# A change to a kernel

A Trainium2 kernel in raw Bass. Each change is traced through the code before it is run; then its result is given, and at the end why.

## The inputs

The reference program's inputs, by name, type and shape:

~~~text
L0_attn_x: float32 [8, 512, 128]
L0_attn_Wq: float32 [128, 1024]
L0_attn_bq: float32 [1024]
L0_attn_Wk: float32 [128, 64]
L0_attn_bk: float32 [64]
L0_attn_Wv: float32 [128, 64]
L0_attn_bv: float32 [64]
L0_attn_Wo: float32 [1024, 128]
L0_attn_bo: float32 [128]
L0_ffn_gate_w: float32 [128, 8]
L0_ffn_gate_b: float32 [8]
L0_ffn_w1: float32 [8, 128, 128]
L0_ffn_b1: float32 [8, 128]
L0_ffn_w2: float32 [8, 128, 128]
L0_ffn_b2: float32 [8, 128]
L0_ffn_w3: float32 [8, 128, 128]
L0_ffn_b3: float32 [8, 128]
~~~

## The kernel

This version passes the check below. Parts that the changes do not touch are left out, as marked.

~~~python
from contextlib import ExitStack
import concourse.bass as bass
from concourse import mybir
F32 = mybir.dt.float32
F32R = mybir.dt.float32r
ALU = mybir.AluOpType
ACT = mybir.ActivationFunctionType
AX = mybir.AxisListType
P = 128
EPS = 1e-5
def wait(engine, semaphore, value):
    if isinstance(value, int) and value <= 0:
        return
    engine.wait_ge(semaphore, value)
def at(start, count=1):
    return slice(start, start + count) if isinstance(start, int) else bass.ds(start, count)
def macaron_kernel(nc, x, Wq, bq, Wk, bk, Wv, bv, Wo, bo, gate_w, gate_b, w1, b1, w2, b2, w3, b3, out):
    B, S, D = x.shape
    E = gate_w.shape[1]
    DK = Wk.shape[1]
    H = Wq.shape[1] // DK
    TPB = S // P
    NT = B * TPB
    NCH = H * DK // P
    SLOT = 32
    GROUPS = B // TPB
    QUADS = H // TPB
    HPQ = H // QUADS
    STEPS = HPQ * TPB
    SCALE = float(DK) ** -0.5
    assert D == P and E == 8 and DK == 64 and TPB == 4 and HPQ == 4
    with ExitStack() as ctx:
        def sb(name, shape, dt=F32):
            return ctx.enter_context(nc.sbuf_tensor(name, shape, dt))
        def bank(name):
            return ctx.enter_context(nc.psum_tensor(name, [P, 512], F32))
        def sem(name):
            return ctx.enter_context(nc.semaphore(name))
# ... lines 39 to 73 left out
        VB = t2[:, 1, :].rearrange("p (j d) -> p j d", j=TPB)
# ... lines 75 to 80 left out
        wd = nc.dram_tensor("wd", [E, B, TPB, P], F32, kind="Internal").ap()
# ... lines 82 to 84 left out
        def small(k):
            return wb1[:, 5 + k // 2, 256 * (k % 2):256 * (k % 2 + 1)].rearrange("p (t e) -> p t e", e=E)
        pt, ta, tb, oh1, oh2, wtok = (small(k) for k in range(6))
        brow = wb1[0:ROWS, 4, 0:P]
        QA = sb("QA", [P, QUADS, HPQ, S], F32R)
        QB = sb("QB", [P, QUADS, HPQ, S], F32R)
        XA = sb("XA", [P, 2, S], F32R)
        KA = sb("KA", [P, S], F32R)
        KB = sb("KB", [P, S], F32R)
# ... lines 94 to 100 left out
        rzd = nc.dram_tensor("rzd", [2, 2, 2, S], F32, kind="Internal").ap()
        OT = sb("OT_xnT", [P, NCH, S])
        PT = picksT[:, :, :, :].rearrange("p u b t -> p (u b t)").rearrange("p (n s) -> p n s", s=S)
        PD = 4
# ... lines 105 to 111 left out
        OZ = wb1
        xh = QB[:, 0:2, :, :].rearrange("p u h s -> p (u h) s")
        xl = QB[:, 2:4, :, :].rearrange("p u h s -> p (u h) s")
        def xnT(f, b):
            return PT[:, b % PD, :] if f else OT[:, b, :]
# ... lines 117 to 141 left out
        def ffn_sems(f):
            names = ("xn_done", "xn_transposed", "xnT_ready", "logits_done", "gate_chain", "logits_biased",
                     "gate_exp", "probs_ready", "probs_transposed", "picked", "picks_transposed", "indT_ready",
                     "wT_ready", "wsum_done", "wd_written", "wb_loaded", "l1_done", "l2_done", "l3_done",
                     "relu1_done", "relu2_done", "l3_bank_free", "h1_high", "h1_ready", "h2_high", "h2_ready",
                     "x_low", "VB_zeroed", "v_chain", "v_ready", "v_transposed",
                     "VB_ready", "update_done", "x_updated")
            return {n: sem(f"f{f}_{n}") for n in names}
        F = [ffn_sems(0), ffn_sems(1)]
# ... lines 151 to 154 left out
        s_khi = sem("k_high")
        s_ksw, s_vhi, s_vsw = sem("keys_switched"), sem("values_high"), sem("values_switched")
        s_qhi = sem("q_high")
        s_qdup = sem("q_high_copied")
        s_s, s_max = sem("scores_for_max"), sem("max_done")
# ... lines 160 to 172 left out
        def x0_use(b, idx):
            return X0_START + X0_PER_B * b + idx
        def x1_use(b, idx):
            return X1_PER_B * b + idx
        def x0_of_q(b, i, ch):
            if i >= 2:
                return x0_use(b, 2 * (i - 2) + ch)
            if isinstance(b, int) and b == 0:
                return 1 + 3 * i + ch
            return x0_use(b - 1, 6 + 2 * i + ch)
        def x0_bank(use):
            if isinstance(use, int) and use < X0_START:
                return (X0, X1, psP[0], psO[1], psP[1], psO[0])[use]
            return X0
        def x0_of_k(b):
            return 0 if isinstance(b, int) and b == 0 else x0_use(b - 1, 4)
        def x0_of_v(b):
            return 3 if isinstance(b, int) and b == 0 else x0_use(b - 1, 5)
        def x1_of_xt(b):
            return 0 if isinstance(b, int) and b == 0 else x1_use(b - 1, 3)
        def x1_of_mt(b, i):
            first, last = (isinstance(b, int) and b == e for e in (0, B - 1))
            if i == 0:
                return 1 if first else x1_use(b - 1, 6)
            return x1_use(b, {1: 2 if first else 0, 2: 3 if last else 4, 3: 4 if last else 5}[i])
        def x1_of_op(b):
            return x1_use(b, 5) if isinstance(b, int) and b == B - 1 else x1_use(b + 1, 1)
        def x1_of_yt(b):
            return x1_use(b, 6) if isinstance(b, int) and b == B - 1 else x1_use(b + 1, 2)
        X1_ALL = X1_PER_B * B
        LAG = 3
        def side_steps(i, n, has_prev, has_next):
            todo = []
            if i or has_prev:
                if n == 6:
                    todo.append(("reciprocals", None))
            if i < 2 or has_next:
                qb, qi = (0, i + 2) if i < 2 else (1, i - 2)
                for ch, steps in ((0, (3, 4, 5, 6, 7)), (1, (7, 8, 9, 10, 15) if i == 1 else (8, 9, 10, 11, 15))):
                    if n == steps[0]:
                        todo.append(("q", (qb, qi, ch)))
                    if n == steps[1]:
                        todo.append(("q_high", (qb, qi, ch)))
                    if n in steps[2:4]:
                        todo.append(("q_low", (qb, qi, ch, steps.index(n) - 2)))
                    if n == steps[4]:
                        todo.append(("q_copy", (qb, qi, ch)))
            if i == 1 and has_next:
                todo += {7: [("x_normal", None)], 9: [("x_turn", None)], 10: [("x_turned", None)], 11: [("x_low", None)],
                         12: [("k", None)], 13: [("k_high", None)], 14: [("k_low", None)]}.get(n, [])
            if i == 2 and has_next:
                todo += {0: [("v", None)], 1: [("v_bias", None)]}.get(n, [])
            if i < QUADS - 1 or has_next:
                for k in range(STEPS):
                    if k * 13 // STEPS == n:
                        todo.append(("max", k))
                if n == 13:
                    todo.append(("max_row", None))
            if (i or has_prev) and n in (13, 14):
                todo.append(("scale", n - 13))
            if has_prev and i == 1:
                todo += {0: [("out", 0)], 1: [("out", 1)], 2: [("out", 2)], 3: [("out", 3)],
                         4: [("y_bias", None)], 6: [("y_back", None)], 7: [("add_y", None)]}.get(n, [])
            return todo
        def before(b, i, n, steps):
            if n >= steps:
                return b, i, n - steps
            return (b, i - 1, n - steps + STEPS) if i else (b - 1, QUADS - 1, n - steps + STEPS)
# ... lines 241 to 256 left out
        PARTS = [slice(0, NT // 2), slice(NT // 2, NT), slice(0, TPB), slice(TPB, NT), slice(0, NT - TPB), slice(NT - TPB, NT)]
        def bodies(engine, body):
            body(0, False, True)
            with engine.Fori(1, B - 1) as b:
                body(b, True, True)
            body(B - 1, True, False)
        @block.sync
        def _(sp):
            def load_x(b):
                sp.dma_start(xs[:, TPB * b:TPB * (b + 1), :], x[b].rearrange("(j p) d -> p j d", p=P)).then_inc(s_x[b], 16)
# ... lines 267 to 306 left out
            def place_max_row(b, i):
                wait(sp, s_x1d, x1_of_mt(b, i) + 1)
                sp.dma_start(QB[DK:DK + 1, i, :, :].rearrange("o h (j s) -> o (h j) s", j=TPB).bitcast(F32), mT.bitcast(F32)).then_inc(s_mrow, 16)
# ... lines 310 to 323 left out
            def attention():
                sp.wait_ge(s_wl, 4)
                sp.dma_start(wos[:, :, :], Wo.rearrange("(c p) n -> p c n", p=P)).then_inc(s_wo, 16)
                place_max_row(0, 0)
                def body(b, has_prev, has_next):
                    for i in range(QUADS):
                        if i:
                            send_sums(b, i - 1)
                        elif has_prev:
                            send_sums(b - 1, QUADS - 1)
                        if i + 1 < QUADS:
                            place_max_row(b, i + 1)
                        elif has_next:
                            place_max_row(b + 1, 0)
                bodies(sp, body)
# ... lines 339 to 347 left out
        def _(pool):
# ... lines 349 to 352 left out
            def q_copy(b, i, ch):
                wait(pool, s_qhi, 2 * (QUADS * b + i) + ch + 1)
                q = QA[0:DK, i, 2 * ch:2 * ch + 2, :].bitcast(F32)
                one = ones[0:DK, 0:1].unsqueeze(2).to_broadcast([DK, 2, S])
                pool.tensor_tensor(QB[0:DK, i, 2 * ch:2 * ch + 2, :], q, one, ALU.mult).then_inc(s_qdup, 1)
            def exp_low(b, i, n):
                N = STEPS * (QUADS * b + i) + n
                pool.wait_ge(s_exp, N + 1)
                pool.tensor_tensor(Pl[:, n % PD, :], PT[:, n % PD, :], Ph[:, n % PD, :].bitcast(F32), ALU.subtract
                                   ).then_inc(s_lop, 1)
            def xa_low(b):
                wait(pool, s_x1d, x1_of_xt(b) + 1)
                pool.tensor_tensor(XA[:, 1, :], xaT, XA[:, 0, :].bitcast(F32), ALU.subtract).then_inc(s_xal, 1)
            def weight_low(k):
                if k == 3:
                    pool.wait_ge(s_wh, 1)
                else:
                    pool.wait_ge(s_whd, k + 1)
                hi, lo = (wqhi[:, :], wqlo[:, :]) if k == 3 else (
                    t[:, k, :, :].rearrange("p e o -> p (e o)") for t in (whi, wlo))
                pool.tensor_tensor(lo, wraw[k], hi.bitcast(F32), ALU.subtract).then_inc(s_wl, 1)
            def gate(f):
                s = F[f]
                for stage, arg in gate_steps(f):
                    if stage == "turn":
                        if f == 1 and arg == B - 1:
                            pool.wait_ge(s_sc, QUADS * B)
                            pads()
                        pool.wait_ge(s["xnT_ready"], arg + 1)
                        pool.tensor_tensor(xl[:, arg, :], xnT(f, arg), xh[:, arg, :].bitcast(F32), ALU.subtract
                                           ).then_inc(s["x_low"], 1)
                    elif stage == "weights":
                        weight_low(arg)
            def pads():
                pool.memset(indp[:, :, :], 0.0)
                pool.memset(wp, 0.0).then_inc(s_pads, 1)
            def experts(f):
                s = F[f]
                def split2(e, m):
                    pool.wait_ge(s["h2_high"], m + 1)
                    pool.tensor_tensor(h2l[:, e % 2, :], t2[:, e % 2, :], h2h[:, e % 2, :].bitcast(F32), ALU.subtract
                                       ).then_inc(s["h2_ready"], 1)
                def body(b):
                    for e in range(E):
                        split2(e, E * b + e)
                with pool.Fori(0, B) as b:
                    body(b)
                pool.wait_ge(s["h2_ready"], B * E)
                pool.memset(VB, 0.0).then_inc(s["VB_zeroed"], 1)
            def add_update(b):
                pool.wait_ge(s_uc, b)
                xb = xs[:, TPB * b:TPB * (b + 1), :].rearrange("p j d -> p (j d)")
                pool.tensor_tensor(xb, xb, wb1[:, b - 1, :], ALU.add).then_inc(s_u, 1)
            def attention():
                for b in range(1, TPB - 1):
                    add_update(b)
                xa_low(0)
                for b in range(TPB - 1, B):
                    add_update(b)
                for i in range(2):
                    for ch in range(2):
                        q_copy(0, i, ch)
                def body(b, has_prev, has_next):
                    for i in range(QUADS):
                        for n in range(STEPS):
                            if n % TPB != TPB - 1:
                                exp_low(b, i, n)
                            for stage, arg in side_steps(i, n, has_prev, has_next):
                                if stage == "q_copy":
                                    q_copy(b + arg[0], *arg[1:])
                                elif stage == "x_low":
                                    xa_low(b + 1)
                bodies(pool, body)
            pool.wait_ge(s_bt, 1)
            pads()
            gate(0)
            experts(0)
            weight_low(3)
            attention()
            gate(1)
            experts(1)
        @block.tensor
        def _(pe):
            pe.wait_ge(s_id, 1)
            pe.wait_ge(s_rows, 16 * 7)
            pe.transpose(psP[0][:, 0:ROWS], brow[:, :], ident[0:ROWS, 0:ROWS]).then_inc(s_bt, 1)
            def product(out, layer, e, high, low):
                pe.matmul(out, whi[:, layer, e, :], high, start=True, stop=False)
                pe.matmul(out, whi[:, layer, e, :], low, start=False, stop=False)
                return pe.matmul(out, wlo[:, layer, e, :], high, start=False, stop=True)
            def layer1(s, e, m, b):
                wait(pe, s["relu1_done"], m - 1)
                product(psS[e % 2][:, :], 0, e, xh[:, at(b), :].rearrange("p o s -> p (o s)"),
                        xl[:, at(b), :].rearrange("p o s -> p (o s)")).then_inc(s["l1_done"], 1)
            def layer2(s, e, m):
                pe.wait_ge(s["h1_ready"], m + 1)
                wait(pe, s["relu2_done"], m - 1)
                product(psP[e % 2][:, :], 1, e, h1h[:, e % 2, :], h1l[:, e % 2, :]).then_inc(s["l2_done"], 1)
            def layer3(s, e, m):
                pe.wait_ge(s["h2_ready"], m + 1)
                pe.wait_ge(s["l3_bank_free"], m + 1)
                product(psO[e % 2][:, :], 2, e, h2h[:, e % 2, :], h2l[:, e % 2, :]).then_inc(s["l3_done"], 1)
            def gate(f):
                s = F[f]
                def turn_x(b):
                    pe.wait_ge(s["xn_done"], TPB * (b + 1))
                    wait(pe, s["xnT_ready"], b - 1)
                    for j in range(TPB):
                        mm = pe.transpose(psS[b % 2][:, P * j:P * (j + 1)], xn[:, b % 2, j, :], ident[:, :])
                    mm.then_inc(s["xn_transposed"], 1)
                def logits(b):
                    if f == 0 and b == 0:
                        pe.wait_ge(s_gb, 16 * (1 + TPB))
                    pe.wait_ge(s["xnT_ready"], b + 1)
                    q = b % TPB
                    pe.matmul(psO[b // TPB][SLOT * q:SLOT * (q + 1), :], gws[:, :], xnT(f, b), start=True, stop=True
                              ).then_inc(s["logits_done"], 1)
                pending = None
                for stage, arg in gate_steps(f):
                    if stage == "turn":
                        if f == 1 and arg == 0:
                            pe.wait_ge(s_oz, H * B)
                        turn_x(arg)
                        if pending is not None:
                            logits(pending)
                        pending = arg
                    elif pending is not None and stage in ("bias", "weights", "stats", "reciprocals"):
                        logits(pending)
                        pending = None
                    if stage == "probs":
                        pe.wait_ge(s["probs_ready"], arg + 1)
                        if f == 1 and arg == 1:
                            pe.wait_ge(s_x1d, X1_ALL)
                        for j in range(TPB):
                            mm = pe.transpose(psX[arg][:, P * j:P * (j + 1)], prs[:, arg, P * j:P * (j + 1)], ident[:, :])
                        mm.then_inc(s["probs_transposed"], 1)
                    elif stage == "picks":
                        pe.wait_ge(s["picked"], arg + 1)
                        if arg == 1:
                            pe.wait_ge(s["relu2_done"], 2)
                        elif f == 0:
                            pe.wait_ge(s_bc, 1)
                        for src, bank in ((indp, psX[arg]), (wp, psP[arg])):
                            for q in range(TPB):
                                b = TPB * arg + q
                                mm = pe.transpose(bank[:, P * q:P * (q + 1)],
                                                  src[:, TPB * b:TPB * (b + 1), :].rearrange("p t e -> p (t e)"), ident[:, :])
                            mm.then_inc(s["picks_transposed"], 1)
                    elif stage == "layer1":
                        if arg == 0:
                            pe.wait_ge(s["x_low"], 1)
                            if f == 0:
                                pe.wait_ge(s_wl, 1)
                        if arg < 2:
                            pe.wait_ge(s["xnT_ready"], B - 1 + arg)
                        layer1(s, arg, arg, 0)
                    elif stage == "layer2":
                        if f == 0:
                            pe.wait_ge(s_wl, 2)
                        if arg == 0:
                            pe.wait_ge(s["wT_ready"], 1)
                        layer2(s, arg, arg)
                    elif stage == "end_weigh":
                        for n in range(STEPS - LAG, STEPS):
                            weigh(B - 1, QUADS - 1, n)
                    elif stage == "out":
                        for k in arg:
                            out_proj(B - 1, k)
                    elif stage == "y_back":
                        y_back(B - 1)
                pe.wait_ge(s["indT_ready"], 1)
                pe.matmul(psX[0][:, 0:NT * E], ones[:, :], wtok[:, :, :].rearrange("p t e -> p (t e)"), start=True, stop=True
                          ).then_inc(s["picks_transposed"], 1)
            def experts(f):
                s = F[f]
                if f == 0:
                    pe.wait_ge(s_wl, 3)
                pe.wait_ge(s["x_low"], B)
                pe.wait_ge(s["wT_ready"], GROUPS)
                def body(b, has_next):
                    for e in range(E):
                        m = E * b + e
                        if e + 4 < E or has_next:
                            layer1(s, (e + 4) % E, m + 4, b if e + 4 < E else b + 1)
                        if e + 2 < E or has_next:
                            layer2(s, (e + 2) % E, m + 2)
                        layer3(s, e, m)
                body(0, True)
                with pe.Fori(1, B - 1) as b:
                    body(b, True)
                body(B - 1, False)
            def update(f):
                s = F[f]
                pe.wait_ge(s["v_ready"], 1)
                pe.wait_ge(s["wsum_done"], 1)
                pe.transpose(psX[0][:, 0:P], vrep[:, :, :].rearrange("p j e -> p (j e)"), ident[:, :]).then_inc(s["v_transposed"], 1)
                pe.wait_ge(s["VB_ready"], 1)
                for b in range(B - 3 if f == 0 else B):
                    apply_update(f, b)
            def apply_update(f, b):
                s = F[f]
                bank = update_banks[b % len(update_banks)]
                if f == 0 and b >= len(update_banks):
                    pe.wait_ge(s["x_updated"], 1)
                    wait(pe, s_uc, b - len(update_banks))
                elif f == 1:
                    wait(pe, s["x_updated"], b + 1 - len(update_banks))
                pe.matmul(bank[:, :], indT[:, b, :], VB.rearrange("p j d -> p (j d)"), start=True, stop=True
                          ).then_inc(s["update_done"], 1)
            def x_turn(b):
                pe.wait_ge(s_axn, b + 1)
                wait(pe, s_x1d, x1_of_xt(b))
                for j in range(TPB):
                    mm = pe.transpose(X1[:, P * j:P * (j + 1)], xn[:, 0, j, :], ident[:, :])
                mm.then_inc(s_x1f, 1)
            def k_proj(b):
                wait(pe, s_x1d, x1_of_xt(b) + 1)
                wait(pe, s_x0d, x0_of_k(b))
                pe.matmul(X0[:, :], wks[:, :], xaT, start=True, stop=True).then_inc(s_x0f, 1)
            def v_proj(b):
                bank = x0_bank(x0_of_v(b))
                if bank is X0:
                    wait(pe, s_x0d, x0_of_v(b))
                for j in range(TPB):
                    mm = pe.matmul(bank[:, DK * j:DK * (j + 1)], xaT[:, P * j:P * (j + 1)], wvs[:, :], start=True, stop=True)
                mm.then_inc(s_x0f, 1)
            def q_proj(b, i, ch):
                c = 2 * i + ch
                bank = x0_bank(x0_of_q(b, i, ch))
                if bank is X0:
                    wait(pe, s_x0d, x0_of_q(b, i, ch))
                if ch == 0:
                    pe.wait_ge(s_xal, b + 1)
                cols = slice(P * c, P * (c + 1))
                pe.matmul(bank[:, :], wqhi[:, cols], XA[:, 0, :], start=True, stop=False)
                pe.matmul(bank[:, :], wqhi[:, cols], XA[:, 1, :], start=False, stop=False)
                pe.matmul(bank[:, :], wqlo[:, cols], XA[:, 0, :], start=False, stop=True).then_inc(s_x0f, 1)
            def scores_for_max(b, i, k):
                g = QUADS * b + i
                if k in (0, STEPS // 2):
                    wait(pe, s_x0d, x0_of_q(b, i, 2 * k // STEPS) + 1)
                if k == 0:
                    if i == 0:
                        pe.wait_ge(s_khi, b + 1)
                wait(pe, s_max, STEPS * g + k - 1)
                h, j = k // TPB, k % TPB
                pe.matmul(psS[k % 2][:, :], QA[:, i, h, P * j:P * (j + 1)], (KAn if i == 0 else KA)[:, :], start=True, stop=True
                          ).then_inc(s_s, 1)
            def turn_max(b, i):
                pe.wait_ge(s_max, STEPS * (QUADS * b + i + 1))
                wait(pe, s_x1d, x1_of_mt(b, i))
                pe.transpose(X1[0:STEPS, 0:P], mx[:, i % 2, :], ident[:, :]).then_inc(s_x1f, 1)
            def scores(b, i, n):
                g = QUADS * b + i
                N = STEPS * g + n
                h, t = n // TPB, n % TPB
                if n == 0:
                    pe.wait_ge(s_mrow, 16 * (g + 1))
                    pe.wait_ge(s_qdup, 2 * (g + 1))
                    if i == 0:
                        pe.wait_ge(s_ksw, b + 1)
                wait(pe, s_exp, N - 1)
                ps = psP[n % 2][:, :]
                pe.matmul(ps, KA[:, P * t:P * (t + 1)], QA[:, i, h, :], start=True, stop=False)
                pe.matmul(ps, KB[:, P * t:P * (t + 1)], QB[:, i, h, :], start=False, stop=True).then_inc(s_st, 1)
            def weigh(b, i, n):
                N = STEPS * (QUADS * b + i) + n
                h, t = n // TPB, n % TPB
                if t == 0:
                    wait(pe, s_oz, HPQ * (QUADS * b + i) + h - 1)
                if n == 0 and i == 0:
                    pe.wait_ge(s_vsw, b + 1)
                    if isinstance(b, int) and b == 0:
                        pe.wait_ge(s_x0d, X0_START)
                if t == TPB - 1:
                    wait(pe, s_lod, HPQ * (QUADS * b + i) + h + 1)
                else:
                    wait(pe, s_lop, (TPB - 1) * (HPQ * (QUADS * b + i) + h) + t + 1)
                vh, vl = (v[:, t, h % 2:h % 2 + 2, :].rearrange("p u d -> p (u d)") for v in (Vh, Vl))
                ps = psO[h % 2][:, :]
                pe.matmul(ps, vh, Ph[:, n % PD, :], start=(t == 0), stop=False)
                pe.matmul(ps, vl, Ph[:, n % PD, :], start=False, stop=False)
                pe.matmul(ps, vh, Pl[:, n % PD, :], start=False, stop=(t == TPB - 1)).then_inc(s_pv, 1)
            def out_proj(b, k):
                if k == 0:
                    wait(pe, s_x1d, x1_of_op(b))
                    pe.wait_ge(s_wo, 16)
                pe.wait_ge(s_sc, QUADS * b + k + 1)
                for c in (2 * k, 2 * k + 1):
                    mm = pe.matmul(X1[:, :], wos[:, c, :], OT[:, c, :], start=(c == 0), stop=(c == NCH - 1))
                if c == NCH - 1:
                    mm.then_inc(s_x1f, 1)
            def y_back(b):
                wait(pe, s_x1d, x1_of_yt(b))
                for j in range(TPB):
                    mm = pe.transpose(X1[:, P * j:P * (j + 1)], yT[:, P * j:P * (j + 1)], ident[:, :])
                mm.then_inc(s_x1f, 1)
            def attention():
                pe.wait_ge(s_wa, 16 * 4)
                x_turn(0)
                apply_update(0, B - 3)
                apply_update(0, B - 2)
                k_proj(0)
                apply_update(0, B - 1)
                pe.wait_ge(s_wl, 4)
                q_proj(0, 0, 0)
                pe.wait_ge(s_uc, B - 1)
                q_proj(0, 0, 1)
                for k in range(STEPS):
                    scores_for_max(0, 0, k)
                    if k == 1:
                        q_proj(0, 1, 0)
                    elif k == 3:
                        v_proj(0)
                    elif k == 5:
                        q_proj(0, 1, 1)
                turn_max(0, 0)
                def body(b, has_prev, has_next):
                    for i in range(QUADS):
                        for n in range(STEPS):
                            late = before(b, i, n, LAG) if n >= LAG or i or has_prev else None
                            if late and n == 0:
                                weigh(*late)
                            scores(b, i, n)
                            if n and ("max_row", None) in side_steps(i, n - 1, has_prev, has_next):
                                turn_max(*((b, i + 1) if i + 1 < QUADS else (b + 1, 0)))
                            for stage, arg in side_steps(i, n, has_prev, has_next):
                                nb, ni = (b, i + 1) if i + 1 < QUADS else (b + 1, 0)
                                if stage == "out":
                                    out_proj(b - 1, arg)
                                elif stage == "y_back":
                                    y_back(b - 1)
                                elif stage == "q":
                                    q_proj(b + arg[0], arg[1], arg[2])
                                elif stage == "x_turn":
                                    x_turn(b + 1)
                                elif stage == "k":
                                    k_proj(b + 1)
                                elif stage == "v":
                                    v_proj(b + 1)
                                elif stage == "max":
                                    scores_for_max(nb, ni, arg)
                            if late and n:
                                weigh(*late)
                bodies(pe, body)
            gate(0)
            experts(0)
            update(0)
            attention()
            gate(1)
            experts(1)
            update(1)
        @block.scalar
        def _(act):
            def relu1(s, e, m):
                act.wait_ge(s["l1_done"], m + 1)
                wait(act, s["h1_ready"], m - 1)
                act.activation(t1[:, e % 2, :], psS[e % 2][:, :], ACT.Relu, bias=bcol[:, R_B1 + e:R_B1 + e + 1]
                               ).then_inc(s["relu1_done"], 1)
            def relu2(s, e, m):
                act.wait_ge(s["l2_done"], m + 1)
                wait(act, s["h2_ready"], m - 1)
                act.activation(t2[:, e % 2, :], psP[e % 2][:, :], ACT.Relu, bias=bcol[:, R_B2 + e:R_B2 + e + 1]
                               ).then_inc(s["relu2_done"], 1)
                wait(act, s["l3_done"], m - 1)
                act.wait_ge(s["relu2_done"], m + 1)
                act.copy(h2h[:, e % 2, :], t2[:, e % 2, :]).then_inc(s["h2_high"], 1)
            def wq_high():
                act.copy(wqhi[:, :], wraw[3]).then_inc(s_wh, 1)
            def root(k):
                act.wait_ge(s_var, k + 1)
                act.activation(std[:, PARTS[k]], var[:, PARTS[k]], ACT.Sqrt).then_inc(s_std, 1)
            def gate(f):
                s = F[f]
                for stage, arg in gate_steps(f):
                    if stage == "turn":
                        act.wait_ge(s["xn_transposed"], arg + 1)
                        if f == 1:
                            wait(act, s["x_low"], arg - PD + 1)
                            wait(act, s["logits_done"], arg - PD + 1)
                        act.copy(xh[:, arg, :], psS[arg % 2][:, :])
                        act.copy(xnT(f, arg), psS[arg % 2][:, :]).then_inc(s["xnT_ready"], 1)
                    elif stage == "picks":
                        if f == 0:
                            act.wait_ge(s_wl, 2)
                        else:
                            act.wait_ge(s["x_low"], B - 1 + arg)
                        act.wait_ge(s["picks_transposed"], 2 * arg + 2)
                        act.copy(wT[:, TPB * arg:TPB * (arg + 1), :].rearrange("p b t -> p (b t)"), psP[arg][:, :]
                                 ).then_inc(s["wT_ready"], 1)
                    elif stage == "layer1":
                        if arg == 0:
                            act.wait_ge(s["xn_transposed"], B)
                        relu1(s, arg, arg)
                    elif stage == "layer2":
                        if f == 0 and arg == 0:
                            act.wait_ge(s_wl, 3)
                        relu2(s, arg, arg)
                    elif stage == "root":
                        root(arg)
                        if f == 0 and arg == 0:
                            act.wait_ge(s_bt, 1)
                            act.copy(bcol[:, :], psP[0][:, 0:ROWS]).then_inc(s_bc, 1)
                    elif stage == "exp":
                        act.wait_ge(s["logits_biased"], arg + 1)
                        act.activation(prs[:, arg, :], lgs, ACT.Exp, bias=gst[:, arg, 0:1], accum_out=gst[:, arg, 1:2]
                                       ).then_inc(s["gate_exp"], 1)
                    elif stage == "end_head":
                        take_head(B - 1, QUADS - 1, HPQ - 1)
                    elif stage == "y_bias":
                        y_bias(B - 1)
            def experts(f):
                s = F[f]
                def body(b, has_next):
                    for e in range(E):
                        m = E * b + e
                        if e + 4 < E or has_next:
                            relu1(s, (e + 4) % E, m + 4)
                        if e + 2 < E or has_next:
                            relu2(s, (e + 2) % E, m + 2)
                body(0, True)
                with act.Fori(1, B - 1) as b:
                    body(b, True)
                body(B - 1, False)
            def x_turned(b):
                wait(act, s_x1f, x1_of_xt(b) + 1)
                if not (isinstance(b, int) and b == 0):
                    act.wait_ge(s_x0f, x0_of_q(b - 1, QUADS - 1, 1) + 1)
                act.copy(XA[:, 0, :], X1[:, :])
                act.copy(xaT, X1[:, :]).then_inc(s_x1d, 1)
            def k_high(b):
                wait(act, s_x0f, x0_of_k(b) + 1)
                wait(act, s_ksw, b)
                if not (isinstance(b, int) and b == 0):
                    act.wait_ge(s_s, STEPS * (QUADS * (b - 1) + 1))
                act.activation(KAn[:, :], X0[:, :], ACT.Identity, bias=bcol[:, R_BK:R_BK + 1]).then_inc(s_khi, 1)
            def q_high(b, i, ch):
                c = 2 * i + ch
                wait(act, s_x0f, x0_of_q(b, i, ch) + 1)
                wait(act, s_st, STEPS * (QUADS * b + i - QUADS + 1))
                bank = x0_bank(x0_of_q(b, i, ch))
                for r in range(2):
                    ins = act.activation(QA[0:DK, i, 2 * ch + r, :], bank[DK * r:DK * (r + 1), :], ACT.Identity,
                                         bias=bcol[DK * r:DK * (r + 1), R_BQ + c:R_BQ + c + 1])
                ins.then_inc(s_qhi, 1)
            def exponent(b, i, n):
                N = STEPS * (QUADS * b + i) + n
                act.wait_ge(s_st, N + 1)
                wait(act, s_pv, N - PD + 1)
                act.activation(PT[:, n % PD, :], psP[n % 2][:, :], ACT.Exp, scale=SCALE)
                act.activation(Ph[:, n % PD, :], psP[n % 2][:, :], ACT.Exp, scale=SCALE).then_inc(s_exp, 1)
            def take_head(b, i, h):
                act.wait_ge(s_pv, TPB * (H * b + HPQ * i + h + 1))
                wait(act, s_sc, QUADS * b + i - 1)
                act.copy(OZ[:, HPQ * (i % 2) + h, :], psO[h % 2][:, :]).then_inc(s_oz, 1)
            def y_bias(b):
                wait(act, s_x1f, x1_of_op(b) + 1)
                act.activation(yT, X1[:, :], ACT.Identity, bias=bcol[:, R_BO:R_BO + 1]).then_inc(s_x1d, 1)
            def copy_update(b):
                act.wait_ge(F[0]["update_done"], b + 1)
                act.copy(wb1[:, b - 1, :], update_banks[b % len(update_banks)][:, :]).then_inc(s_uc, 1)
            def attention():
                copy_update(1)
                root(2)
                for b in range(2, B - 3):
                    copy_update(b)
                x_turned(0)
                copy_update(B - 3)
                copy_update(B - 2)
                k_high(0)
                copy_update(B - 1)
                for i in range(2):
                    for ch in range(2):
                        q_high(0, i, ch)
                root(3)
                def body(b, has_prev, has_next):
                    for i in range(QUADS):
                        for n in range(STEPS):
                            exponent(b, i, n)
                            for stage, arg in side_steps(i, n, has_prev, has_next):
                                if stage == "q_high":
                                    q_high(b + arg[0], *arg[1:])
                                elif stage == "x_turned":
                                    x_turned(b + 1)
                                elif stage == "k_high":
                                    k_high(b + 1)
                                elif stage == "y_bias":
                                    y_bias(b - 1)
                            if n % TPB == LAG and (n > LAG or i or has_prev):
                                hb, hi, hn = before(b, i, n, LAG + 1)
                                take_head(hb, hi, hn // TPB)
                bodies(act, body)
            gate(0)
            experts(0)
            wq_high()
            attention()
            gate(1)
            experts(1)
        @block.vector
        def _(dve):
            for t in (gws, gbc, vrep):
                dve.memset(t[tuple(slice(None) for _ in t.shape)], 0.0)
            dve.memset(ones[:, :], 1.0)
            for e in range(E):
                dve.memset(prio[:, e:e + 1], float(E - e))
            dve.memset(lgs, 0.0)
            dve.memset(prs[0:1, 0, :], -1.0).then_inc(s_zero, 1)
            dve.wait_ge(s_zero, 1)
            dve.tensor_copy(Vh[:, :, 1, :], ones[:, 0:DK].unsqueeze(1).to_broadcast([P, TPB, DK]))
            dve.tensor_copy(Vl[:, :, 1, :], lgs[:, 0:DK].unsqueeze(1).to_broadcast([P, TPB, DK]))
            dve.tensor_copy(KB[DK:P, :], lgs[DK:P, :]).then_inc(s_zero, 1)
            dve.wait_ge(s_zero, 2)
            dve.tensor_copy(KB[DK:DK + 1, :], prs[0:1, 0, :]).then_inc(s_zero, 1)
            ln_count = [0]
            def ln_link(ins):
                ln_count[0] += 1
                ins.then_inc(s_ln, 1)
                dve.wait_ge(s_ln, ln_count[0])
            def tile_stats(b):
                for j in range(TPB):
                    ins = dve.bn_stats(stats[:, at(TPB * b + j), :].rearrange("p o k -> p (o k)"),
                                       xs[:, at(TPB * b + j), :].rearrange("p o d -> p (o d)"))
                return ins
            def moments(k):
                t = PARTS[k]
                ln_link(dve.tensor_tensor(mean[:, t], stats[:, t, 1], stats[:, t, 4], ALU.add))
                ln_link(dve.tensor_tensor(mdif[:, t], stats[:, t, 1], stats[:, t, 4], ALU.subtract))
                ln_link(dve.tensor_tensor(var[:, t], stats[:, t, 2], stats[:, t, 5], ALU.add))
                ln_link(dve.tensor_tensor(sq[:, t], mdif[:, t], mdif[:, t], ALU.mult))
                ln_link(dve.tensor_scalar(var[:, t], var[:, t], 1.0 / D, EPS, ALU.mult, ALU.add))
                ln_link(dve.tensor_scalar(mean[:, t], mean[:, t], 0.5, None, ALU.mult))
                dve.scalar_tensor_tensor(out=var[:, t], in0=sq[:, t], scalar=0.25, in1=var[:, t], op0=ALU.mult, op1=ALU.add
                                         ).then_inc(s_var, 1)
            def split1(s, e, m):
                dve.wait_ge(s["relu1_done"], m + 1)
                wait(dve, s["l2_done"], m - 1)
                dve.tensor_copy(h1h[:, e % 2, :], t1[:, e % 2, :]).then_inc(s["h1_high"], 1)
                dve.wait_ge(s["h1_high"], m + 1)
                dve.tensor_tensor(h1l[:, e % 2, :], t1[:, e % 2, :], h1h[:, e % 2, :].bitcast(F32), ALU.subtract
                                  ).then_inc(s["h1_ready"], 1)
            def invert(k):
                dve.wait_ge(s_std, k + 1)
                ln_link(dve.reciprocal(rstd[:, PARTS[k]], std[:, PARTS[k]]))
            def gate(f):
                s = F[f]
                count = [0]
                def link(ins):
                    count[0] += 1
                    ins.then_inc(s["gate_chain"], 1)
                    dve.wait_ge(s["gate_chain"], count[0])
                def normal(b):
                    wait(dve, s["xn_transposed"], b - 1)
                    for j in range(TPB):
                        t = TPB * b + j
                        dve.tensor_scalar(xn[:, b % 2, j, :], xs[:, t, :], mean[:, t:t + 1], rstd[:, t:t + 1],
                                          ALU.subtract, ALU.mult).then_inc(s["xn_done"], 1)
                def bias(g):
                    dve.wait_ge(s["logits_done"], TPB * (g + 1))
                    wait(dve, s["gate_exp"], g)
                    if f == 0 and g == 0:
                        dve.wait_ge(s_gb, 16 * (1 + TPB))
                    link(dve.tensor_scalar(lgs, psO[g][:, :], gbc[:, 0:1], None, ALU.add))
                    dve.tensor_reduce(gst[:, g, 0:1], lgs, AX.X, ALU.max, negate=True).then_inc(s["logits_biased"], 1)
                def probs(g):
                    dve.wait_ge(s["gate_exp"], g + 1)
                    link(dve.reciprocal(gst[:, g, 2:3], gst[:, g, 1:2]))
                    dve.tensor_scalar(prs[:, g, :], prs[:, g, :], gst[:, g, 2:3], None, ALU.mult).then_inc(s["probs_ready"], 1)
# ... lines 920 to 944 left out
                for stage, arg in gate_steps(f):
# ... lines 946 to 951 left out
                    elif stage == "moments":
                        if f == 0 or arg == 5:
                            ins.then_inc(s_stats, 1)
                            dve.wait_ge(s_stats, {0: 1, 1: 2, 5: 5}[arg])
# ... lines 956 to 992 left out
            def experts(f):
# ... lines 994 to 1000 left out
                def body(b, slot, last):
                    for e in range(E):
                        if e + 4 < E or not last:
                            split1(s, (e + 4) % E, E * b + e + 4)
                        if isinstance(b, int) and b == 0:
# ... lines 1006 to 1024 left out
                def link(ins):
                    count[0] += 1
                    ins.then_inc(s["v_chain"], 1)
                    dve.wait_ge(s["v_chain"], count[0])
# ... lines 1029 to 1044 left out
            def x_normal(b):
                wait(dve, s_x1f, 0 if isinstance(b, int) and b == 0 else x1_of_xt(b - 1) + 1)
                for j in range(TPB):
                    t = at(TPB * b + j)
                    ins = dve.tensor_scalar(xn[:, 0, j, :], xs[:, t, :].rearrange("p o d -> p (o d)"), mean[:, t], rstd[:, t],
                                            ALU.subtract, ALU.mult)
                ins.then_inc(s_axn, 1)
            def k_low(b):
                dve.wait_ge(s_khi, b + 1)
                dve.scalar_tensor_tensor(out=KBn, in0=X0[0:DK, :], scalar=bcol[0:DK, R_BK:R_BK + 1], in1=KAn[0:DK, :],
                                         op0=ALU.add, op1=ALU.subtract).then_inc(s_x0d, 1)
            def v_bias(b):
                wait(dve, s_x0f, x0_of_v(b) + 1)
                wait(dve, s_vsw, b)
                dve.tensor_tensor(Vn, x0_bank(x0_of_v(b))[:, 0:TPB * DK].rearrange("p (j d) -> p j d", j=TPB),
                                  bvb[:, :].unsqueeze(1).to_broadcast([P, TPB, DK]), ALU.add).then_inc(s_x0d, 1)
            def q_low(b, i, ch, r):
                c = 2 * i + ch
                wait(dve, s_qhi, 2 * (QUADS * b + i) + ch + 1)
                rows = slice(DK * r, DK * (r + 1))
                ins = dve.scalar_tensor_tensor(out=QA[DK:2 * DK, i, 2 * ch + r, :], in0=x0_bank(x0_of_q(b, i, ch))[rows, :],
                                               scalar=bcol[rows, R_BQ + c:R_BQ + c + 1], in1=QA[0:DK, i, 2 * ch + r, :],
                                               op0=ALU.add, op1=ALU.subtract)
                if r == 1:
                    ins.then_inc(s_x0d, 1)
            def row_max(b, i, k):
                dve.wait_ge(s_s, STEPS * (QUADS * b + i) + k + 1)
                dve.tensor_reduce(mx[:, i % 2, k:k + 1], psS[k % 2][:, :], AX.X, ALU.max).then_inc(s_max, 1)
            def max_turned(b, i):
                wait(dve, s_x1f, x1_of_mt(b, i) + 1)
                wait(dve, s_mrow, 16 * (QUADS * b + i))
                dve.tensor_copy(mT, X1[0:STEPS, 0:P]).then_inc(s_x1d, 1)
            def switch_keys(b):
                wait(dve, s_st, H * TPB * b)
                wait(dve, s_x0d, x0_of_k(b) + 1)
                dve.tensor_copy(KA[:, :], KAn[:, :])
                dve.tensor_copy(KB[0:DK, :], KBn).then_inc(s_ksw, 1)
            def switch_values(b):
                wait(dve, s_pv, H * TPB * b)
                wait(dve, s_x0d, x0_of_v(b) + 1)
                for u in (0, 2):
                    ins = dve.tensor_copy(Vh[:, :, u, :], Vn)
                ins.then_inc(s_vhi, 1)
                dve.wait_ge(s_vhi, b + 1)
                for u in (0, 2):
                    ins = dve.tensor_tensor(Vl[:, :, u, :], Vn, Vh[:, :, u, :].bitcast(F32), ALU.subtract)
                ins.then_inc(s_vsw, 1)
            def exp_low(b, i, n):
                g = QUADS * b + i
                dve.wait_ge(s_exp, STEPS * g + n + 1)
                dve.tensor_tensor(Pl[:, n % PD, :], PT[:, n % PD, :], Ph[:, n % PD, :].bitcast(F32), ALU.subtract
                                  ).then_inc(s_lod, 1)
            def reciprocals(b, i):
                g = QUADS * b + i
                wait(dve, s_zc, 16 * HPQ * (g + 1))
                wait(dve, s_rzd, 16 * g)
                dve.reciprocal(rc, zc).then_inc(s_rc, 1)
            def scale(b, i, par):
                g = QUADS * b + i
                slot = HPQ * (i % 2)
                if par == 0:
                    wait(dve, s_rzb, 32 * (g + 1))
                    if i == 0 and not (isinstance(b, int) and b == 0):
                        dve.wait_ge(s_x1f, x1_of_op(b - 1) + 1)
                rows = slice(DK * par, DK * (par + 1))
                ins = dve.tensor_tensor(OT[rows, 2 * i:2 * i + 2, :], OZ[rows, slot + par:slot + HPQ:2, :], rzb[rows, :, :],
                                        ALU.mult)
                if par == 1:
                    ins.then_inc(s_sc, 1)
            def add_y(b):
                wait(dve, s_x1f, x1_of_yt(b) + 1)
                xb = xs[:, at(TPB * b, TPB), :]
                dve.tensor_tensor(xb, xb, X1[:, :].rearrange("p (j d) -> p j d", j=TPB), ALU.add).then_inc(s_x1d, 1)
            def attention():
# ... lines 1119 to 1124 left out
                def updated_stats(b):
                    dve.wait_ge(s_u, b)
                    return tile_stats(b)
# ... lines 1128 to 1155 left out
                switch_values(0)
                def body(b, has_prev, has_next):
                    for i in range(QUADS):
                        for n in range(STEPS):
                            if n % TPB == 0 and (n or i or has_prev):
                                exp_low(*before(b, i, n, 1))
                            if i == 0 and n == LAG and has_prev:
                                switch_values(b)
                            for stage, arg in side_steps(i, n, has_prev, has_next):
                                nb, ni = (b, i + 1) if i + 1 < QUADS else (b + 1, 0)
                                pb, pi = (b, i - 1) if i else (b - 1, QUADS - 1)
# ... lines 1167 to 1182 left out
                                elif stage == "max_row":
                                    max_turned(nb, ni)
                                    if i == 1 and has_prev:
                                        tile_stats(b - 1)
                    if has_next:
                        switch_keys(b + 1)
                bodies(dve, body)
# ... lines 1190 to 1196 left out
_INS = ["L0_attn_x", "L0_attn_Wq", "L0_attn_bq", "L0_attn_Wk", "L0_attn_bk", "L0_attn_Wv", "L0_attn_bv", "L0_attn_Wo",
        "L0_attn_bo", "L0_ffn_gate_w", "L0_ffn_gate_b", "L0_ffn_w1", "L0_ffn_b1", "L0_ffn_w2", "L0_ffn_b2", "L0_ffn_w3",
        "L0_ffn_b3"]
def kernel(**inputs):
# ... lines 1201 to 1206 left out
    for name in _INS:
        a = _np.ascontiguousarray(inputs[name])
        arrays[f"in_{name}"] = a
        args.append(nc.dram_tensor(f"in_{name}", a.shape, _mybir.dt.from_np(a.dtype), kind="ExternalInput").ap())
    shape = inputs["L0_attn_x"].shape
    args.append(nc.dram_tensor("out_0", shape, _mybir.dt.float32, kind="ExternalOutput").ap())
# ... lines 1213 to 1216 left out
~~~

## The check

Each version is built for the chip and then run in the instruction-level simulator with its race detector on. The run must end, and the outputs must be finite and agree with the reference within bounds. A version can fail by a data race, a semaphore race, a deadlock, NaN or inf, wrong values, a read of memory that it has not written, or a refusal by the build. The simulator fills memory that was never written with NaN and refuses most reads of bytes that still belong to an earlier tile.

## Change 1, to the kernel above

~~~diff
--- before.py
+++ after.py
@@ -673,7 +673,8 @@
                             late = before(b, i, n, LAG) if n >= LAG or i or has_prev else None
                             if late and n == 0:
                                 weigh(*late)
-                            scores(b, i, n)
+                            if n:
+                                scores(b, i, n)
                             if n and ("max_row", None) in side_steps(i, n - 1, has_prev, has_next):
                                 turn_max(*((b, i + 1) if i + 1 < QUADS else (b + 1, 0)))
                             for stage, arg in side_steps(i, n, has_prev, has_next):
@@ -692,6 +693,10 @@
                                     v_proj(b + 1)
                                 elif stage == "max":
                                     scores_for_max(nb, ni, arg)
+                                    if n == 0 and arg == 0:
+                                        scores(b, i, n)
+                            if n == 0 and not (i < QUADS - 1 or has_next):
+                                scores(b, i, n)
                             if late and n:
                                 weigh(*late)
                 bodies(pe, body)
~~~

### Trace

1. Diff, in order.
 - Hunk 1: in the TensorE attention body, `scores(b, i, n)` at its old place now runs only for `n` ≥ 1. Touches psP[n % 2], KA, KB, QA, QB, and the waits on s_mrow, s_qdup, s_ksw, s_exp.
 - Hunk 2a: at stage "max" with `n == 0 and arg == 0`, `scores(b, i, 0)` runs after `scores_for_max(nb, ni, 0)` (psS[0], QA, KA or KAn).
 - Hunk 2b: where no next quad exists, it runs after the side steps of n = 0.

2. Is score 0 issued exactly once per quad? `k * 13 // STEPS == n` with STEPS = 16 gives k = 0 and k = 1 at n = 0. The "max" stages exist under `i < QUADS - 1 or has_next`; hunk 2b uses the negation. So there is one issue in every quad, including (B-1, 3). s_st still counts scores in order 0, 1, …; `weigh` for n = 0 still precedes. The count closes.

3. Does the new order at n = 0 form a cycle? For i = 2 the order becomes weigh, v, max 0, score 0, max 1. `v_proj(b + 1)` waits on `x0_of_v(b + 1)` = x0_use(b, 5), met by k_low at (i = 1, n = 14). Max 0 waits on s_max ≥ 16(g+1) - 1, already met by turn_max of that quad, and on the q_low of the next quad. For (b, 0) that is `x0_use(b - 1, 8)`, done during (b-1, 3); for i = 1, 2, 3 it is also drained one quad earlier. With ni = 0, s_khi ≥ b + 2 is met in i = 1. None of these needs score 0 of the current quad. For b = 0 the vector prologue is left out in part, but ACT's printed prologue (`q_high(0, i, ch)`, `root(3)`) does not wait on scores. No cycle shows.

4. Are the PSUM banks disturbed? Score 0 uses psP[0] and still waits on s_exp ≥ N - 1; max 0 uses psS[0] and still waits on s_max. The two are different banks, and each keeps its guard. This closes.

5. Which waits did the moved call supply to its former successors? `scores` at n = 0 holds `wait_ge(s_mrow, 16 * (g + 1))`, `wait_ge(s_qdup, 2 * (g + 1))` and, for i = 0, `pe.wait_ge(s_ksw, b + 1)`. Max 0 now comes ahead of all three. It reads QA, not QB, so s_mrow does not concern it; its QA rows are covered by s_x0d, since q_low follows q_high through s_qhi. That leaves s_ksw, which guards KA.

6. Does max 0 read KA? The line is `(KAn if i == 0 else KA)[:, :]`, with the callee's i equal to ni. At body (b, i = 0, n = 0), ni = 1, so it reads KA. KA is written by DVE: `dve.tensor_copy(KA[:, :], KAn[:, :])` in switch_keys, whose following KB copy increments s_ksw.

7. Middle trip, b = 1. At the end of DVE body 0 comes `switch_keys(1)`, after all of quad (0, 3). It waits s_st ≥ 64 (16 heads × 4), then writes KA. On PE, entering b = 1, i = 0, n = 0: `weigh(0, 3, 13)` waits on s_lop, since t = 1; that is Pool's exp_low and carries nothing from switch_keys. Then max 0 of (1, 1) waits on s_x0d ≥ x0_use(0, 8) + 1, which is q_low at (0, 3), earlier on DVE than switch_keys; and on s_max ≥ 16·5 - 1 = 79, which is row_max within (0, 3), also earlier.

8. Could something else order the two? On PE, s_ksw ≥ 2 is now waited only in score 0, behind max 0 on the queue. In the reverse direction, switch_keys waits on s_st ≥ 64, scores of batch 0, and on s_x0d; neither covers the read by max 0 of (1, 1). The engines are independent and, as the Trainium skill's architecture overview states, synchronise only through semaphores. So DVE's write of KA and PE's read of KA are unordered; the matmul may take batch 0's keys or a mixture.

9. Other trips. For i = 1, 2 KA is stable within the batch, covered by the wait at i = 0. For i = 3, KAn is read, covered by s_khi. Every b ≥ 1 repeats step 7, including the last. For b = 0, the position of switch_keys(0) is in left-out lines.

10. Weighing: the KA conflict lacks an ordering edge on every schedule from b = 1. Stale keys would feed only the row maximum used as the exponent shift, so wrong or overflowing values are merely possible, and later. The forecast is a data race on KA between `switch_keys` and `scores_for_max(1, 1, 0)`.

Verdict before the run: it fails with a data race (chance of passing: 4 in 100).

### Result

The version failed with a data race.

~~~text
RaceCondition: Single-core race (core 0)
READ(KA) without proper synchronization with prior op WRITE(KA) which is DVE instruction #550, but this READ is only synchronized with DVE instructions through #546.
Prior Instruction I-7583 : DVE TensorCopy wait:S[x0_drained]>=11 out=[dt.float32r@KA_set:[[512, 128], [1, 512]]] in=[dt.float32r@KAn_set:[[512, 128], [1, 512]]] 
Current Instruction I-2312 :  PE Matmult wait:S[max_done]>=R[PE_tmp_2309] out=[dt.float32@psS0_set:[[512, 128], [1, 512]]] in=[dt.float32r@KA_set:[[512, 128], [1, 512]], dt.float32r@QA_set+2048:[[8192, 128], [1, 128]]] start_tensor_calc=True stop_tensor_calc=True tile_size=(128, 128) tile_position=(0, 0)  update:S[scores_for_max]++1
~~~

## Trying a fix

Steps 7 and 8 found this. The READ(KA) into psS0 with QA_set+2048, element offset 2048 being quad 1, is max 0 of (1, 1); I-7583 is the KA copy in `switch_keys(1)`. PE must wait on s_ksw before that matmul; `scores_for_max` is where its first KA read stands.

~~~diff
--- before.py
+++ after.py
@@ -595,4 +595,6 @@
                     if i == 0:
                         pe.wait_ge(s_khi, b + 1)
+                    elif i == 1:
+                        pe.wait_ge(s_ksw, b + 1)
                 wait(pe, s_max, STEPS * g + k - 1)
                 h, j = k // TPB, k % TPB
~~~

Max 0 of quad 1 is now the first KA reader of each batch and waits for both switch copies; quads 2 and 3 follow on PE. The wait stands after the same `weigh` as before the change, and `switch_keys` needs only the previous batch's scores and keys, so no cycle arises. The second wait in `scores` keeps its count. The remaining risk is another ordering that score 0 formerly lent to its successors; the printed guards on QA, psS and X0 speak against it. Chance of passing: 94 in 100.

The patched version passed the check.

The pass confirms that the KA read is now ordered and that the moved score 0 causes no deadlock; the patched version was not run on a chip. The patch cures the fault. It gives up only max 0's lead over `s_ksw` at i = 0; the lead over `s_mrow` and `s_qdup` stays. The forecast's "previous batch's scores and keys" is wrong on keys: `switch_keys(b)` waits on `x0_of_k(b) + 1`, batch b's own keys.

## Why change 1 failed

The rule that decides the case, that engines are ordered only by semaphores, is from the Trainium skill's architecture overview. In the passing kernel, `pe.wait_ge(s_ksw, b + 1)` in score 0 stood ahead of every later PE read of KA in the batch. A chip has the same hazard: a row maximum from old or mixed keys. As that is only the exponent shift, damage to the output depends on its size (not run).

The trace in hindsight. Steps 6, 7 and 8 decided it: KA is read at ni = 1, both waits of max 0 are met by DVE work before `switch_keys(1)`, and nothing else orders the two. Step 9 left b = 0 open because the place of `switch_keys(0)` among the left-out lines is not known. The added wait covers that batch too. Step 3 rested in part on a left-out vector prologue; its finding of no cycle agrees with the pass of the patched version, which keeps the moved order.

To carry over. When a call that holds a semaphore wait is moved later on a queue, list the calls it passes and check, for each buffer they read or write, whether their own waits, or waits that remain earlier on that queue, reach past the last conflicting access by another engine; here the read of KA needed `s_ksw`.
